# A change to a kernel

A Trainium2 kernel in raw Bass. Each change is traced through the code before it is run; then its result is given, and at the end why.

## The inputs

The reference program's inputs, by name, type and shape:

~~~text
x: float32 [16, 256, 256]
ctx_1024: float32 [16, 77, 256]
g_xattn: float32 [1]
g_ffn: float32 [1]
L0_xattn_ln1_g: float32 [256]
L0_xattn_ln1_b: float32 [256]
L0_xattn_ln2_g: float32 [256]
L0_xattn_ln2_b: float32 [256]
L0_xattn_Wq: float32 [256, 1024]
L0_xattn_Wkv: float32 [256, 2048]
L0_xattn_Wo: float32 [1024, 256]
L0_ffn_router_w: float32 [256, 16]
L0_ffn_router_bias: float32 [16]
L0_ffn_expert_gate_w: float32 [15, 256, 128]
L0_ffn_expert_up_w: float32 [15, 256, 128]
L0_ffn_expert_down_w: float32 [15, 128, 256]
L0_ffn_conv_w: float32 [128, 256, 3]
L0_ffn_shared_up_w: float32 [256, 128]
L0_ffn_shared_down_w: float32 [128, 256]
~~~

## The kernel

This version passes the check below. Parts that the changes do not touch are left out, as marked.

~~~python
from contextlib import ExitStack
import concourse.bass as bass
from concourse import mybir
F32 = mybir.dt.float32
F32R = mybir.dt.float32r
ACT = mybir.ActivationFunctionType
ALU = mybir.AluOpType
AX = mybir.AxisListType
P = 128
HALF = P // 2
def build(nc, x, ctx_in, g_xattn, g_ffn, ln1_g, ln1_b, ln2_g, ln2_b, Wq, Wkv, Wo,
          router_w, router_bias, gate_w, up_w, down_w, conv_w, sh_up, sh_down, out):
    B, SQ, D = x.shape
    SC = ctx_in.shape[1]
    INNER = Wq.shape[1]
    DH = HALF
    H = INNER // DH
    PAIRS = H // 2
    KD = D // P
    QT = SQ // P
    NT = B * QT
    SKV = SQ + SC
    SKVE = SKV + SKV % 2
    KT = [(i * P, min(P, SKV - i * P)) for i in range((SKV + P - 1) // P)]
    NKT = len(KT)
    EPS = 1e-5
    SCALE = 1.0 / float(DH) ** 0.5
    assert NKT == 3 and KD == 2 and QT == 2
    with ExitStack() as keep:
        X = keep.enter_context(nc.sbuf_tensor("X", [P, NT, D], F32))
        ident = keep.enter_context(nc.sbuf_tensor("ident", [P, P], F32))
        tanh_g = keep.enter_context(nc.sbuf_tensor("tanh_g", [P, 2], F32))
        h_stats = keep.enter_context(nc.sbuf_tensor("h_stats", [P, NT, 6], F32))
# ... lines 34 to 47 stand in the diff
    I = gate_w.shape[2]
    KS_ = conv_w.shape[2]
    PAD = KS_ - 1
    U32 = mybir.dt.uint32
    I32 = mybir.dt.int32
    assert I == P and NT * E == 512
    with ExitStack() as c:
        def sb(name, shape, dt=F32):
            return c.enter_context(nc.sbuf_tensor(name, shape, dt))
        def sem(name):
            return c.enter_context(nc.semaphore(name))
        def banks(name, n):
            return [c.enter_context(nc.psum_tensor(f"{name}{i}", [P, 512], F32)) for i in range(n)]
        w_gu = sb("w_gu", [P, NE, KD, 2, I])
        w_dn = sb("w_dn", [P, NE, D])
        conv_raw = sb("conv_raw", [P, D, KS_])
        w_cv = sb("w_cv", [P, KS_, KD, I])
        w_su = sb("w_su", [P, KD, I])
# ... lines 66 to 72 stand in the diff
        h_rstd = sb("h_rstd", [P, NT])
        h_eps = sb("h_eps", [P, NT])
        h_half = sb("h_half", [P, NT])
        act_sh = sb("act_sh", [P, 2, SQ])
        gated = sb("gated", [P, 2, SQ])
        logits = sb("logits", [P, NT, E])
# ... lines 79 to 84 stand in the diff
        left = sb("left", [P, NT, E])
        z_sum = sb("z_sum", [P, NT])
        e2 = sb("e2", [P, NT])
        den = sb("den", [P, NT])
# ... lines 89 to 91 left out
        w_id = sb("w_id", [P, 3, NT])
        hot = sb("hot", [P, 3, NT, E])
        scan = sb("scan", [P, 2, NT, E])
        count = sb("count", [P, 4, E])
        count_i = sb("count_i", [P, E], I32)
        slot = sb("slot", [P, NT, E])
        slot_f = sb("slot_f", [P, 2, NT])
        slot_i = sb("slot_i", [P, 2, NT], U32)
# ... lines 100 to 106 stand in the diff
        heT = sb("heT", [P, 2, I])
        ys = sb("ys", [P, 4, D])
        yg = sb("yg", [P, 4, 2, D])
        pt = banks("pt", 2)
        pg = banks("pg", 2)
        ph = banks("ph", 2)
        py = banks("py", 2)
# ... lines 114 to 117 left out
        bconsts = sem("bconsts")
# ... lines 119 to 122 left out
        hid_kept = sem("hid_kept")
# ... lines 124 to 127 left out
        rows_back = sem("rows_back")
        t2_full = sem("t2_full")
        hT2_ready = sem("hT2_ready")
        down_full = sem("down_full")
        shared_added = sem("shared_added")
        gu_full = sem("gu_full")
        silu_done = sem("silu_done")
        gated_ready = sem("gated_ready")
        logits_full = sem("logits_full")
        logits_read = sem("logits_read")
        route = sem("route")
# ... lines 139 to 148 stand in the diff
        heT_full = sem("heT_full")
        heT_ready = sem("heT_ready")
        ey_full = sem("ey_full")
        ey_ready = sem("ey_ready")
        ys_out = [sem(f"ys_out{i}") for i in range(4)]
        yg_in = [sem(f"yg_in{i}") for i in range(4)]
        identity_added = sem("identity_added")
        first_added = sem("first_added")
        route_step = sem("route_step")
        ex_ready = sem("ex_ready")
        final = sem("final")
        stored = sem("stored")
        OFF = 4 * E
        def pipeline(eng, step, tiles, lags, unroll, peeled, tail=0):
            for s_ in range(peeled):
                step(s_, s_ % unroll, [0 <= s_ - n < tiles for n in range(lags)])
            assert (tiles - peeled - tail) % unroll == 0 and peeled % unroll == 0
            with eng.Fori(0, (tiles - peeled - tail) // unroll) as i:
                for u in range(unroll):
                    step(peeled + unroll * i + u, u, [True] * lags)
            for s_ in range(tiles - tail, tiles + lags - 1):
                step(s_, s_ % unroll, [0 <= s_ - n < tiles for n in range(lags)])
        def router_pass(eng, step):
            pipeline(eng, step, B, 3, 2, 4, tail=2)
# ... lines 173 to 179 stand in the diff
            return t[:, bass.ds(bt, 1), :].rearrange("p a d -> p (a d)")
        block = c.enter_context(nc.Block())
        @block.sync
        def _(sp):
            sp.dma_start(conv_raw[:], conv_w).then_inc(conv_in, 16)
            sp.dma_start(w_su[:], sh_up.rearrange("(k p) i -> p k i", p=P)).then_inc(misc_in, 16)
            sp.dma_start(w_sd[:], sh_down).then_inc(misc_in, 16)
            sp.dma_start(w_rt[:], router_w.rearrange("(k p) e -> p k e", p=P)).then_inc(misc_in, 16)
            sp.dma_start(bias[:], router_bias.partition_broadcast(P)).then_inc(misc_in, 16)
            for k in range(KD):
                rows = slice(k * P, (k + 1) * P)
                sp.dma_start(w_gu[:, :, k, 0, :], gate_w[:, rows, :].rearrange("e p i -> p e i")).then_inc(exp_in, 16)
                sp.dma_start(w_gu[:, :, k, 1, :], up_w[:, rows, :].rearrange("e p i -> p e i")).then_inc(exp_in, 16)
            sp.dma_start(w_dn[:], down_w.rearrange("e i d -> i e d")).then_inc(exp_in, 16)
            sp.wait_ge(scattered, 16 * 2 * NT)
            def load(i, u):
                sp.dma_start(xs[:, u], slots_x[bass.ds(i * P, P), :]).then_inc(xs_in[u], 16)
            for i in range(4):
                load(i, i)
# ... lines 199 to 221 stand in the diff
            pool.tensor_tensor(h_rstd[:], h_mv[:, :, 1], h_eps[:], ALU.add).then_inc(h_std, 1)
            pool.wait_ge(h_std, 1)
            for tiles in (slice(0, 4 * QT), slice(4 * QT, NT)):
# ... lines 225 to 251 stand in the diff
                    nc.scalar.activation(hT[:, u, :, PAD:PAD + SQ],
# ... lines 253 to 263 stand in the diff
                        act.wait_ge(gu_full, s_ - 1)
                    nc.scalar.activation(hT[:, u, :, PAD:PAD + SQ],
                                         pt[u][:].rearrange("p (k t) -> p k t", k=KD), ACT.Copy).then_inc(hT2_ready, 1)
                    if not isinstance(s_, int) or s_ + 1 < B:
                        rows_again(s_ + 1, (u + 1) % 2)
                if live[1]:
                    v = (u - 1) % 2
                    act.wait_ge(gu_full, s_)
                    if known(s_ - 2):
                        act.wait_ge(gated_ready, s_ - 2)
                    nc.scalar.activation(act_sh[:, v, :], pg[v][:, 0:SQ], ACT.Silu).then_inc(silu_done, 1)
            shared_pass(act, shared_step)
            def step(s_, u, live):
                if live[1]:
                    v = (u - 1) % 2
                    act.wait_ge(egu_full, s_)
                    if known(s_ - 2):
                        act.wait_ge(he_ready, s_ - 2)
                    nc.scalar.activation(act_e[:, v, :], pg[v][:, 0:I], ACT.Silu).then_inc(esilu, 1)
                if live[2]:
                    v = u % 2
                    act.wait_ge(heT_full, s_ - 1)
# ... lines 286 to 306 stand in the diff
                                      tap_bank[j][:, 0:KD * I].rearrange("p (k i) -> p k i", k=KD)
                                      ).then_inc(cv_ready, 1)
            dve.wait_ge(misc_in, 16 * 4)
            def router_step(s_, u, live):
                if live[0]:
                    if known(s_ - 1):
                        dve.wait_ge(hid_kept, s_ - 1)
# ... lines 314 to 316 left out
                    for t in range(QT):
                        n = QT * s_ + t
                        last = ts(h_row[:, u, t, :], rows_of(X, n), rows_of(h_mv, n)[:, 0:1],
                                  h_rstd[:, bass.ds(n, 1)], ALU.subtract, ALU.mult)
                    last.then_inc(hid_ready, 1)
                if live[2]:
                    dve.wait_ge(logits_full, s_ - 1)
                    tt(logits[:, bass.ds(QT * (s_ - 2), QT), :],
                       ph[u][:, 0:QT * E].rearrange("p (t e) -> p t e", t=QT),
                       bias[:].unsqueeze(1).to_broadcast([P, QT, E]), ALU.add).then_inc(logits_read, 1)
# ... lines 327 to 329 left out
            def then(ins):
                steps[0] += 1
                ins.then_inc(route_step, 1)
                dve.wait_ge(route_step, steps[0])
# ... lines 334 to 337 left out
            dve.wait_ge(logits_read, B)
            dve.wait_ge(hid_kept, B)
# ... lines 340 to 348 left out
            tt(hot[:, 2], hot[:, 0], hot[:, 1], ALU.add).then_inc(route, 1)
# ... lines 350 to 363 left out
            then(nc.vector.tensor_copy(count[:, 1, :], count_i[:]))
            a, b_, d = 1, 2, 1
            while d < E:
                nc.vector.tensor_copy(count[:, b_, 0:d], count[:, a, 0:d])
                then(tt(count[:, b_, d:E], count[:, a, d:E], count[:, a, 0:E - d], ALU.add))
# ... lines 369 to 378 stand in the diff
            for i in range(2):
# ... lines 380 to 421 stand in the diff
            then(nc.vector.tensor_reduce(z_sum[:], ex[:], AX.X, ALU.add))
            then(nc.vector.scalar_tensor_tensor(den[:], z_sum[:], 1e-6, e2[:], ALU.mult, ALU.add))
            then(ts(den[:], den[:], 1.0, None, ALU.add))
            then(nc.vector.reciprocal(w_top[:, 0, :], den[:]))
            then(ts(w_top[:, 0, :], w_top[:, 0, :], tanh_g[:, 1:2], None, ALU.mult))
            then(tt(w_top[:, 1, :], w_top[:, 0, :], e2[:], ALU.mult))
            then(ts(w_id[:, 0:2, :], choice[:], float(E - 1 - OFF), None, ALU.is_equal))
# ... lines 429 to 451 stand in the diff
            for j in range(KS_):
                for k in range(KD):
                    last = nc.tensor.transpose(tap_bank[j][:, k * I:(k + 1) * I],
# ... lines 455 to 461 stand in the diff
                for t in range(QT):
                    for k in range(KD):
                        last = nc.tensor.transpose(pt[u][:, k * SQ + t * P:k * SQ + (t + 1) * P],
                                                   h_row[:, u, t, k * P:(k + 1) * P], ident[:])
                last.then_inc(full, 1)
            def router_step(s_, u, live):
# ... lines 468 to 472 left out
                if live[1]:
# ... lines 474 to 477 left out
                    for t in range(QT):
                        for k in range(KD):
                            last = nc.tensor.matmul(ph[v][:, t * E:(t + 1) * E],
                                                    hT[:, v, k, PAD + t * P:PAD + (t + 1) * P], w_rt[:, k, :],
                                                    start=(k == 0), stop=(k == KD - 1))
                    last.then_inc(logits_full, 1)
            router_pass(pe, router_step)
            def shared_step(s_, u, live):
                if live[0]:
                    pe.wait_ge(rows_back, s_ + 1)
                    if known(s_ - 1):
                        pe.wait_ge(hT2_ready, s_ - 1)
                    transposes(u, t2_full)
                if live[1]:
                    v = (u - 1) % 2
                    pe.wait_ge(hT2_ready, s_)
                    if known(s_ - 2):
                        pe.wait_ge(gated_ready, s_ - 2)
                    taps = [(k, j) for k in range(KD) for j in range(KS_)]
                    for n, (k, j) in enumerate(taps):
                        nc.tensor.matmul(pg[v][:, 0:SQ], w_cv[:, j, k, :], hT[:, v, k, j:j + SQ],
                                         start=(n == 0), stop=(n == len(taps) - 1))
                    for k in range(KD):
                        last = nc.tensor.matmul(pg[v][:, SQ:2 * SQ], w_su[:, k, :], hT[:, v, k, PAD:PAD + SQ],
                                                start=(k == 0), stop=(k == KD - 1))
                    last.then_inc(gu_full, 1)
                if isinstance(s_, int) and s_ == 1:
                    pe.wait_ge(route, 1)
                    flat = hot[:, 2].rearrange("p t e -> p (t e)")
                    nc.tensor.matmul(py[0][:], tri[:], flat, start=True, stop=True)
                    nc.tensor.matmul(py[1][:], all_ones[:], flat, start=True, stop=True).then_inc(rank_full, 1)
                if live[2]:
                    pe.wait_ge(gated_ready, s_ - 1)
                    if known(s_ - 3):
                        pe.wait_ge(shared_added, s_ - 3)
                    for t in range(QT):
                        last = nc.tensor.matmul(py[u][:, t * D:(t + 1) * D], gated[:, u, t * P:(t + 1) * P], w_sd[:],
# ... lines 515 to 521 stand in the diff
            def fetch_expert(tile, r):
                pe.reg_load(expert_reg[r], tile_e[0:1, bass.ds(tile, 1)])
            def expert_of(r):
                return pe.snap(expert_reg[r], min_val=0, max_val=NE - 1)
            fetch_expert(0, 0)
# ... lines 527 to 537 stand in the diff
                    e = expert_of((u - 1) % 4)
                    pe.wait_ge(xT_ready, s_)
                    if known(s_ - 2):
                        pe.wait_ge(he_ready, s_ - 2)
                    for k in range(KD):
                        last = nc.tensor.matmul(pg[v][:, 0:2 * I], xT[:, v, k * P:(k + 1) * P],
                                                w_gu[:, bass.ds(e, 1), k].rearrange("p a g i -> p (a g i)"),
# ... lines 545 to 551 stand in the diff
                    if known(s_ - 3):
                        pe.wait_ge(heT_ready, s_ - 3)
                    nc.tensor.transpose(ph[v][:, 0:I], he[:, v, :], ident[:]).then_inc(heT_full, 1)
                if live[3]:
                    v = (u - 3) % 2
                    e = expert_of((u - 3) % 4)
                    pe.wait_ge(heT_ready, s_ - 2)
                    if known(s_ - 4):
                        pe.wait_ge(ey_ready, s_ - 4)
                    nc.tensor.matmul(py[v][:, 0:D], heT[:, v, :],
                                     w_dn[:, bass.ds(e, 1), :].rearrange("p a d -> p (a d)"),
                                     start=True, stop=True).then_inc(ey_full, 1)
            routed_tiles(pe, step)
def attention(nc, X, h_stats, ident, tanh_g, x, ctx_in, g_xattn, g_ffn, ln1_g, ln1_b, ln2_g, ln2_b,
              Wq, Wkv, Wo, slots_x, s):
    B, SQ, D, SC, INNER, DH, H, PAIRS, KD, QT, SKV, SKVE, KT, NKT, EPS, SCALE = (
# ... lines 568 to 576 left out
    with ExitStack() as c:
        def sb(name, shape, dt=F32):
            return c.enter_context(nc.sbuf_tensor(name, shape, dt))
        def sem(name):
            return c.enter_context(nc.semaphore(name))
        def banks(name, n):
            return [c.enter_context(nc.psum_tensor(f"{name}{i}", [P, 512], F32)) for i in range(n)]
        wq = sb("wq", [P, 2, KD, INNER], F32R)
        wkv = sb("wkv", [P, 2, KD, 2 * INNER], F32R)
        wo = sb("wo", [P, PAIRS, D])
        stage = sb("stage", [P, 2, INNER])
        gb = sb("gb", [P, 4, KD])
        ones = sb("ones", [P, DH])
# ... lines 590 to 596 stand in the diff
        mv = sb("mv", [P, 2, QT + 1, 2])
        rstd = sb("rstd", [P, 2, QT + 1])
        lT32 = sb("lT32", [P, KD, SKVE])
        lT = sb("lT", [P, 2, 2, KD, SKVE], F32R)
        KS = sb("KS", [P, RING, 2, 2, SKVE], F32R)
        QS = sb("QS", [P, RING, 2, 2, SQ], F32R)
# ... lines 603 to 607 left out
        OT = sb("OT", [P, 2, SQ])
# ... lines 609 to 626 left out
        zeros_set = sem("zeros_set")
# ... lines 628 to 687 left out
        def pipeline(eng, step):
            def written_out(n):
                bb = n // UNROLL * 2
                step(bb, n - PAIRS * bb, lambda lag: 0 <= n - lag < N)
            for n in range(UNROLL):
                written_out(n)
            with eng.Fori(0, (N - 2 * UNROLL) // UNROLL) as i:
                for u in range(UNROLL):
                    step(2 * i + 2, u, lambda lag: True)
            for n in range(N - UNROLL, N + LAG_Y + 2):
                written_out(n)
        def exists(b):
            return not isinstance(b, int) or b < B
        def known(v):
            return not isinstance(v, int) or v >= 1
        block = c.enter_context(nc.Block())
        @block.sync
        def _(sp):
            sp.dma_start(ctx_t[0:SC, :], ctx_in[0]).then_inc(ctx_loaded, 16)
            rows = x.rearrange("b (q p) d -> p (b q) d", p=P)
            first = slice(0, 2 * QT)
            sp.dma_start(X[:, first, :], rows[:, first, :]).then_inc(x_in, 16)
# ... lines 710 to 713 left out
            for i, (w, k, n) in enumerate(pieces):
                if i >= 2:
                    sp.wait_ge(w_lo, i - 1)
                sp.dma_start(stage[:, i % 2, :], w[k * P:(k + 1) * P, n * INNER:(n + 1) * INNER]
                             ).then_inc(w_in[i % 2], 16)
            sp.dma_start(wo[:], Wo.rearrange("(q p) d -> p q d", p=P)).then_inc(wo_in, 16)
            for q in range(1, 4):
                part = slice(q * B // 4 * QT if q > 1 else 2 * QT, (q + 1) * B // 4 * QT)
                sp.dma_start(X[:, part, :], rows[:, part, :]).then_inc(x_rest, 16)
            sp.wait_ge(zeros_set, 1)
            def step(bb, u, has):
                r = u % RING
                if has(0):
                    sp.wait_ge(q_hi, PAIRS * bb + u + 1)
                    sp.dma_start(QS[HALF:P, r, 0, 0].bitcast(F32), QS[0:HALF, r, 0, 0].bitcast(F32)
                                 ).then_inc(q_dup[r], 16)
                    sp.dma_start(QS[0:HALF, r, 1, 0].bitcast(F32), QS[HALF:P, r, 1, 0].bitcast(F32)
                                 ).then_inc(q_dup[r], 16)
                b = bb + u // PAIRS
                if u % PAIRS < CLEARED and exists(b):
                    sp.dma_start(slots_x[bass.ds((CLEARED * b + u % PAIRS) * P, P), :], zeros[:]
                                 ).then_inc(slots_clear, 16)
                if u % PAIRS == 6 and exists(b + 2):
                    sp.wait_ge(ctx_used, b + 2)
                    sp.dma_start(ctx_t[0:SC, :], ctx_in[bass.ds(b + 2, 1)].rearrange("a s d -> (a s) d")
                                 ).then_inc(ctx_loaded, 16)
            sp.wait_ge(ctx_used, 1)
            sp.dma_start(ctx_t[0:SC, :], ctx_in[1]).then_inc(ctx_loaded, 16)
            pipeline(sp, step)
            sp.wait_ge(slots_clear, 16 * CLEARED * B)
        @block.gpsimd
        def _(pool):
            pool.memset(ident[:], 0.0).then_inc(consts, 1)
            pool.memset(ones[:], 1.0).then_inc(consts, 1)
            pool.memset(neg_half[:], -0.5).then_inc(consts, 1)
            pool.memset(eps[:], EPS).then_inc(consts, 1)
            pool.memset(mv[:].rearrange("p a t s -> p (a t s)"), 1.0).then_inc(consts, 1)
            pool.memset(lT32[:, :, SKV:SKVE], 0.0).then_inc(consts, 1)
            pool.wait_ge(consts, 1)
            pool.affine_select(out=ident[:], in_=ident[:], compare_op=ALU.not_equal, fill=1.0, base=0,
                               pattern=[[-1, P]], channel_multiplier=1).then_inc(tables, 1)
            pool.memset(zeros[:], 0.0).then_inc(zeros_set, 1)
            pool.wait_ge(consts, 6)
            def inv_std(j, which, n):
                pool.wait_ge(ln_dve, 2 * j + 1 + which)
                pool.tensor_tensor(rstd[:, which, 0:n], mv[:, which, 0:n, 1], eps[:, 0:n], ALU.add
                                   ).then_inc(ln_rstd, 1)
                pool.wait_ge(ln_rstd, 4 * j + 2 * which + 1)
                pool.tensor_tensor(rstd[:, which, 0:n], rstd[:, which, 0:n], neg_half[:, 0:n], ALU.pow
                                   ).then_inc(ln_rstd, 1)
            def step(bb, u, has):
                b, p = bb + u // PAIRS, u % PAIRS
                if has(LAG_AV):
                    m, v = PAIRS * bb + u - LAG_AV, (u - LAG_AV) % 2
                    for i in range(NKT):
                        _, _, free, value = filled("S", NKT * PAIRS, bb, NKT * (u - LAG_AV) + i)
                        pool.wait_ge(free, value + 1)
                    if known(m - 1):
                        pool.wait_ge(ov_full, m - 1)
                    total = prob_sum[:, v, :].rearrange("p (h q) -> p h q", h=2)
                    pool.tensor_tensor(total, probs[:, v, 0:2, 0:SQ], probs[:, v, 0:2, SQ:2 * SQ], ALU.add
                                       ).then_inc(summed, 1)
                    pool.wait_ge(summed, 2 * m + 1)
                    kn = KT[2][1]
                    pool.tensor_tensor(prob_sum[0:kn, v, :], prob_sum[0:kn, v, :], probs[0:kn, v, 2, :], ALU.add
                                       ).then_inc(summed, 1)
                if p < 2 and exists(b + 1) and exists(b):
                    inv_std(b + 1, p, QT + 1 - p)
# ... lines 782 to 785 left out
        def _(act):
            act.dma_start(tanh_g[:, 0:1], g_xattn.partition_broadcast(P)).then_inc(gate_in, 16)
            act.dma_start(tanh_g[:, 1:2], g_ffn.partition_broadcast(P)).then_inc(gate_in, 16)
            hi = [wq[:, 0, k, :] for k in range(KD)] + \
                 [wkv[:, 0, k, n * INNER:(n + 1) * INNER] for n in range(2) for k in range(KD)]
            for i, w in enumerate(hi):
                act.wait_ge(w_in[i % 2], 16 * (i // 2 + 1))
                nc.scalar.activation(w, stage[:, i % 2, :], ACT.Copy).then_inc(w_hi, 1)
# ... lines 794 to 796 left out
            def step(bb, u, has):
# ... lines 798 to 815 left out
                if has(0):
                    n, bank, _, _ = filled("K", PAIRS, bb, u)
                    act.wait_ge(pj_full, n + 1)
                    for half in range(2):
                        rows = slice(half * HALF, (half + 1) * HALF)
                        last = copy(KS[rows, r, half, :, :],
# ... lines 822 to 840 left out
        def _(dve):
            tt = nc.vector.tensor_tensor
# ... lines 843 to 847 left out
            def layer_norm(j, part, v):
# ... lines 849 to 862 left out
                if part == 1:
# ... lines 864 to 870 left out
                    for t in range(QT):
                        last = nc.vector.bn_stats(stats[:, t, :], z[:, t, :])
# ... lines 873 to 875 left out
                    for t in range(QT):
                        last = nc.vector.bn_aggr(mv[:, 1, t, :], stats[:, t, :])
                    last.then_inc(ln_dve, 1)
                if part == 2:
                    dve.wait_ge(ln_rstd, 4 * j + 4)
                    for t in range(QT):
                        last = nc.vector.tensor_scalar(z[:, t, :], z[:, t, :], mv[:, 1, t, 0:1],
# ... lines 883 to 917 left out
            def step(bb, u, has):
# ... lines 919 to 933 left out
                if (u - done - 1) % PAIRS == 0 and has(LAG_Y + 1):
                    j = bb + (u - done - 1) // PAIRS
                    dve.wait_ge(y_full, PAIRS * (j + 1))
                    for t in range(QT):
                        row = X[:, bass.ds(QT * j + t, 1), :].rearrange("p a d -> p (a d)")
                        last = nc.vector.scalar_tensor_tensor(row, yb[:, t * D:(t + 1) * D], tanh_g[:, 0:1], row,
# ... lines 940 to 968 left out
        def _(pe):
            mm = nc.tensor.matmul
            def split3(out, lhs, rhs):
                for k in range(KD):
                    for i, (a, r) in enumerate(((0, 0), (0, 1), (1, 0))):
                        last = mm(out, lhs(a, k), rhs(r, k), start=(k == 0 and i == 0),
# ... lines 975 to 984 left out
            def step(bb, u, has):
                b, p, r, w = bb + u // PAIRS, u % PAIRS, u % RING, (u // PAIRS) % 2
                first = isinstance(bb, int) and bb == 0 and u == 0
                def scores(i):
# ... lines 989 to 994 left out
                    for half in range(2):
# ... lines 996 to 999 left out
                        last = mm(o, KS[:, m, head, 1, k0:k0 + kn], QS[:, m, head, 1, :], start=False, stop=True)
# ... lines 1001 to 1023 left out
                if has(LAG_AV):
# ... lines 1025 to 1042 left out
                    for half in range(2):
                        last = mm(ov[half * HALF:(half + 1) * HALF, SQ:2 * SQ], ones[:],
# ... lines 1045 to 1067 left out
                if has(LAG_ROW):
# ... lines 1069 to 1073 left out
                    for qt in range(QT):
                        last = nc.tensor.transpose(bank[0:2, qt * P:(qt + 1) * P],
# ... lines 1076 to 1079 left out
                if has(LAG_Y):
# ... lines 1081 to 1086 left out
                    for t in range(QT):
                        last = mm(yb[:, t * D:(t + 1) * D], OT[:, v, t * P:(t + 1) * P], wo[:, q, :],
# ... lines 1089 to 1110 left out
~~~

## The check

Each version is built for the chip and then run in the instruction-level simulator with its race detector on. The run must end, and the outputs must be finite and agree with the reference within bounds. A version can fail by a data race, a semaphore race, a deadlock, NaN or inf, wrong values, a read of memory that it has not written, or a refusal by the build. The simulator fills memory that was never written with NaN and refuses most reads of bytes that still belong to an earlier tile.

## Change 1, to the kernel above

~~~diff
--- before.py
+++ after.py
@@ -34,14 +34,14 @@
         E = router_w.shape[1]
         TILES = (2 * B * SQ + E * (P - 1)) // P
         TILES += TILES % 2
-        slots_x = nc.dram_tensor("slots_x", (TILES * P, D), F32, kind="Internal").ap()
-        slots_y = nc.dram_tensor("slots_y", (TILES * P, D), F32, kind="Internal").ap()
+        slots_x = nc.dram_tensor("slots_x", (TILES * P, D + 1), F32, kind="Internal").ap()
+        routed_y = nc.dram_tensor("routed_y", (1 + 2 * B * SQ, D), F32, kind="Internal").ap()
         attention(nc, X, h_stats, ident, tanh_g, x, ctx_in, g_xattn, g_ffn, ln1_g, ln1_b, ln2_g, ln2_b,
                   Wq, Wkv, Wo, slots_x, locals())
         experts(nc, X, h_stats, ident, tanh_g, router_w, router_bias, gate_w, up_w, down_w, conv_w,
-                sh_up, sh_down, slots_x, slots_y, out, locals())
+                sh_up, sh_down, slots_x, routed_y, out, locals())
 def experts(nc, X, h_stats, ident, tanh_g, router_w, router_bias, gate_w, up_w, down_w, conv_w,
-            sh_up, sh_down, slots_x, slots_y, out, s):
+            sh_up, sh_down, slots_x, routed_y, out, s):
     B, SQ, D, KD, QT, NT, EPS, E, TILES = (
         s[n] for n in "B SQ D KD QT NT EPS E TILES".split())
     NE = gate_w.shape[0]
@@ -66,7 +66,7 @@
         w_sd = sb("w_sd", [P, D])
         w_rt = sb("w_rt", [P, KD, E])
         bias = sb("bias", [P, E])
-        hid = sb("hid", [P, NT, D])
+        hid = sb("hid", [P, NT, D + 1])
         hT = sb("hT", [P, 2, KD, PAD + SQ])
         h_row = sb("h_row", [P, 2, QT, D])
         h_mv = sb("h_mv", [P, NT, 2])
@@ -79,6 +79,8 @@
         tri = sb("tri", [P, P])
         all_ones = sb("all_ones", [P, P])
         e_iota = sb("e_iota", [P, E])
+        second_half = sb("second_half", [P, NT])
+        pool_carrier = sb("pool_carrier", [P, 1])
         t_iota = sb("t_iota", [1, TILES])
         ex = sb("ex", [P, NT, E])
         eq = sb("eq", [P, NT, E])
@@ -100,7 +102,8 @@
         ge = sb("ge", [1, TILES, E])
         tile_f = sb("tile_f", [1, TILES])
         tile_e = sb("tile_e", [1, TILES], I32)
-        xs = sb("xs", [P, 4, D])
+        xs = sb("xs", [P, 4, D + 1])
+        goes_to = sb("goes_to", [P, 8], U32)
         xT = sb("xT", [P, 2, D])
         act_e = sb("act_e", [P, 2, I])
         he = sb("he", [P, 2, I])
@@ -139,10 +142,14 @@
         route_exp = sem("route_exp")
         rank_full = sem("rank_full")
         routed = sem("routed")
+        tiles_known = sem("tiles_known")
+        carried = sem("carried")
         scattered = sem("scattered")
         xs_in = [sem(f"xs_in{i}") for i in range(4)]
         xT_full = sem("xT_full")
         xT_ready = sem("xT_ready")
+        goes_ready = sem("goes_ready")
+        second_rows = sem("second_rows")
         egu_full = sem("egu_full")
         esilu = sem("esilu")
         he_ready = sem("he_ready")
@@ -173,7 +180,7 @@
         def shared_pass(eng, step):
             pipeline(eng, step, B, 3, 2, 4, tail=2)
         def routed_tiles(eng, step):
-            pipeline(eng, step, TILES, 4, 4, 8)
+            pipeline(eng, step, TILES, 4, 8, 8)
         def known(v):
             return not isinstance(v, int) or v >= 1
         def rows_of(t, bt):
@@ -199,23 +206,36 @@
             with sp.Fori(0, TILES // 4 - 1) as q:
                 for u in range(4):
                     sp.wait_ge(xT_full, 4 * q + u + 1)
+                    sp.wait_ge(goes_ready, 4 * q + u + 1)
                     load(4 * q + u + 4, u)
+            for u in range(4):
+                sp.wait_ge(ys_out[u], 16 * (TILES // 4))
+            results = routed_y[1:, :].rearrange("(i t p) d -> p t i d", i=2, p=P)
+            def load_results(t):
+                sp.dma_start(yg[:, t % 4], results[:, t]).then_inc(yg_in[t % 4], 16)
+            for t in range(4):
+                load_results(t)
             for t in range(NT):
                 sp.wait_ge(final, t + 1)
+                if t + 4 < NT:
+                    load_results(t + 4)
                 sp.dma_start(out.rearrange("b (q p) d -> p (b q) d", p=P)[:, t, :], X[:, t, :]).then_inc(stored, 16)
             sp.wait_ge(stored, 16 * NT)
         @block.gpsimd
         def _(pool):
             pool.memset(tri[:], 1.0).then_inc(bconsts, 1)
             pool.memset(all_ones[:], 1.0).then_inc(bconsts, 1)
+            pool.memset(second_half[:], float(NT * P)).then_inc(bconsts, 1)
             pool.memset(h_eps[:], EPS).then_inc(bconsts, 1)
             pool.memset(h_half[:], -0.5).then_inc(bconsts, 1)
             pool.memset(hT[:].rearrange("p a k t -> p (a k) t")[:, :, 0:PAD], 0.0).then_inc(bconsts, 1)
             pool.iota(e_iota[:], [[1, E]], base=-OFF, channel_multiplier=0,
                       allow_small_or_imprecise_dtypes=True).then_inc(bconsts, 1)
+            pool.iota(hid[:, :, D:D + 1], [[P, NT]], base=1, channel_multiplier=1,
+                      allow_small_or_imprecise_dtypes=True).then_inc(second_rows, 1)
             pool.iota(t_iota[:], [[P, TILES]], base=0, channel_multiplier=0,
                       allow_small_or_imprecise_dtypes=True).then_inc(bconsts, 1)
-            pool.wait_ge(bconsts, 7)
+            pool.wait_ge(bconsts, 8)
             pool.affine_select(out=tri[:], in_=tri[:], compare_op=ALU.is_gt, fill=0.0, base=0,
                                pattern=[[1, P]], channel_multiplier=-1).then_inc(btables, 1)
             pool.wait_ge(h_var, 1)
@@ -225,27 +245,33 @@
                 pool.tensor_tensor(h_rstd[:, tiles], h_rstd[:, tiles], h_half[:, tiles], ALU.pow).then_inc(h_std, 1)
             pool.wait_ge(hid_kept, B)
             pool.wait_ge(routed, 1)
-            for t in range(NT):
-                for i in range(2):
+            for i in range(2):
+                if i == 1:
+                    pool.wait_ge(scattered, 16 * NT)
+                    pool.tensor_tensor(hid[:, :, D], hid[:, :, D], second_half[:], ALU.add).then_inc(second_rows, 1)
+                pool.wait_ge(second_rows, i + 1)
+                for t in range(NT):
                     pool.indirect_dma_start(
                         out=slots_x, out_offset=bass.IndirectOffsetOnAxis(ap=slot_i[:, i, t:t + 1], axis=0),
                         in_=hid[:, t, :], in_offset=None).then_inc(scattered, 16)
-            for u in range(4):
-                pool.wait_ge(ys_out[u], 16 * (TILES // 4))
-            for t in range(NT):
-                if t >= 4:
-                    pool.wait_ge(final, t - 3)
-                for i in range(2):
+            def step(s_, u, live):
+                if live[3]:
+                    tile8 = (u - 3) % 8
+                    pool.wait_ge(ey_ready, s_ - 2)
+                    pool.wait_ge(goes_ready, s_ - 2)
+                    if known(s_ - 3):
+                        pool.wait_ge(carried, s_ - 3)
+                    pool.tensor_tensor(pool_carrier[:], h_eps[:, 0:1], h_eps[:, 0:1], ALU.add).then_inc(carried, 1)
                     pool.indirect_dma_start(
-                        out=yg[:, t % 4, i, :], out_offset=None, in_=slots_y,
-                        in_offset=bass.IndirectOffsetOnAxis(ap=slot_i[:, i, t:t + 1], axis=0)
-                        ).then_inc(yg_in[t % 4], 16)
+                        out=routed_y, out_offset=bass.IndirectOffsetOnAxis(ap=goes_to[:, tile8:tile8 + 1], axis=0),
+                        in_=ys[:, tile8 % 4, :], in_offset=None).then_inc(ys_out[tile8 % 4], 16)
+            routed_tiles(pool, step)
         @block.scalar
         def _(act):
             def router_step(s_, u, live):
                 if live[0]:
                     act.wait_ge(hid_ready, s_ + 1)
-                    nc.scalar.activation(hid[:, bass.ds(QT * s_, QT), :], h_row[:, u], ACT.Copy).then_inc(hid_kept, 1)
+                    nc.scalar.activation(hid[:, bass.ds(QT * s_, QT), 0:D], h_row[:, u], ACT.Copy).then_inc(hid_kept, 1)
                     act.wait_ge(t_full, s_ + 1)
                     if known(s_ - 1):
                         act.wait_ge(logits_full, s_ - 1)
@@ -253,11 +279,15 @@
                                          pt[u][:].rearrange("p (k t) -> p k t", k=KD), ACT.Copy).then_inc(hT_ready, 1)
             router_pass(act, router_step)
             def rows_again(b, u):
-                nc.scalar.activation(h_row[:, u], hid[:, bass.ds(QT * b, QT), :], ACT.Copy).then_inc(rows_back, 1)
+                nc.scalar.activation(h_row[:, u], hid[:, bass.ds(QT * b, QT), 0:D], ACT.Copy).then_inc(rows_back, 1)
             act.wait_ge(hid_kept, B)
             act.wait_ge(logits_full, B)
             rows_again(0, 0)
             def shared_step(s_, u, live):
+                if isinstance(s_, int) and s_ == 2:
+                    act.wait_ge(ex_ready, 1)
+                    nc.scalar.activation(ex[:], ex[:], ACT.Exp).then_inc(route_exp, 1)
+                    nc.scalar.activation(e2[:], e2[:], ACT.Exp).then_inc(route_exp, 1)
                 if live[0]:
                     act.wait_ge(t2_full, s_ + 1)
                     if known(s_ - 1):
@@ -286,21 +316,14 @@
                     if known(s_ - 3):
                         act.wait_ge(ey_full, s_ - 3)
                     nc.scalar.activation(heT[:, v, :], ph[v][:, 0:I], ACT.Copy).then_inc(heT_ready, 1)
-                if live[3]:
-                    r = (u - 3) % 4
-                    act.wait_ge(ey_ready, s_ - 2)
-                    act.dma_start(slots_y[bass.ds((s_ - 3) * P, P), :], ys[:, r, :]).then_inc(ys_out[r], 16)
             routed_tiles(act, step)
-            act.wait_ge(ex_ready, 1)
-            nc.scalar.activation(ex[:], ex[:], ACT.Exp).then_inc(route_exp, 1)
-            nc.scalar.activation(e2[:], e2[:], ACT.Exp).then_inc(route_exp, 1)
         @block.vector
         def _(dve):
             tt, ts = nc.vector.tensor_tensor, nc.vector.tensor_scalar
             for t in range(NT):
                 last = nc.vector.bn_aggr(h_mv[:, t, :], h_stats[:, t, :])
             last.then_inc(h_var, 1)
-            dve.wait_ge(bconsts, 7)
+            dve.wait_ge(bconsts, 8)
             for j in range(KS_):
                 dve.wait_ge(cv_full, j + 1)
                 nc.vector.tensor_copy(w_cv[:, j, :, :],
@@ -369,10 +392,6 @@
                 a, b_, d = b_, a, 2 * d
             ends = count[:, a, :]
             then(tt(count[:, 3, :], ends, count[:, 0, :], ALU.subtract))
-            then(tt(ge[:], count[0:1, a, :].unsqueeze(1).to_broadcast([1, TILES, E]),
-                    t_iota[:].unsqueeze(2).to_broadcast([1, TILES, E]), ALU.is_le))
-            then(nc.vector.tensor_reduce(tile_f[:], ge[:], AX.X, ALU.add))
-            then(ts(tile_e[:], tile_f[:], float(NE - 1), None, ALU.min))
             then(tt(slot[:], in_tile, scan[:, cur], ALU.add))
             then(tt(slot[:], slot[:], over_t(count[:, 3, :]), ALU.add))
             then(tt(slot[:], of_tile, slot[:], ALU.subtract))
@@ -380,42 +399,6 @@
                 then(tt(eq[:], hot[:, i], slot[:], ALU.mult))
                 then(nc.vector.tensor_reduce(slot_f[:, i, :], eq[:], AX.X, ALU.add))
             ts(slot_i[:], slot_f[:], -1.0, None, ALU.mult).then_inc(routed, 1)
-            def shared_step(s_, u, live):
-                if live[1]:
-                    v = (u - 1) % 2
-                    dve.wait_ge(silu_done, s_)
-                    if known(s_ - 2):
-                        dve.wait_ge(down_full, s_ - 2)
-                    tt(gated[:, v, :], pg[v][:, SQ:2 * SQ], act_sh[:, v, :], ALU.mult).then_inc(gated_ready, 1)
-                if live[2]:
-                    dve.wait_ge(down_full, s_ - 1)
-                    for t in range(QT):
-                        row = rows_of(X, QT * (s_ - 2) + t)
-                        last = nc.vector.scalar_tensor_tensor(row, py[u][:, t * D:(t + 1) * D], tanh_g[:, 1:2], row,
-                                                              ALU.mult, ALU.add)
-                    last.then_inc(shared_added, 1)
-            shared_pass(dve, shared_step)
-            def step(s_, u, live):
-                if live[0]:
-                    v = u % 2
-                    dve.wait_ge(xT_full, s_ + 1)
-                    if known(s_ - 1):
-                        dve.wait_ge(egu_full, s_ - 1)
-                    nc.vector.tensor_copy(xT[:, v, :], pt[v][:, 0:D]).then_inc(xT_ready, 1)
-                if live[1]:
-                    v = (u - 1) % 2
-                    dve.wait_ge(esilu, s_)
-                    if known(s_ - 2):
-                        dve.wait_ge(heT_full, s_ - 2)
-                    tt(he[:, v, :], pg[v][:, I:2 * I], act_e[:, v, :], ALU.mult).then_inc(he_ready, 1)
-                if live[3]:
-                    v, r = (u - 3) % 2, (u - 3) % 4
-                    dve.wait_ge(ey_full, s_ - 2)
-                    turns = 16 * ((s_ - 3) // 4) if isinstance(s_, int) else 4 * (s_ - u - (0 if u == 3 else 4))
-                    if known(turns):
-                        dve.wait_ge(ys_out[r], turns)
-                    nc.vector.tensor_copy(ys[:, r, :], py[v][:, 0:D]).then_inc(ey_ready, 1)
-            routed_tiles(dve, step)
             tt(e2[:], best[:, 1, :], best[:, 0, :], ALU.subtract)
             tt(ex[:], logits[:], over_e(best[:, 0, :]), ALU.subtract).then_inc(ex_ready, 1)
             dve.wait_ge(route_exp, 2)
@@ -429,23 +412,64 @@
             then(tt(w_id[:, 0:2, :], w_id[:, 0:2, :], w_top[:], ALU.mult))
             tt(w_top[:], w_top[:], w_id[:, 0:2, :], ALU.subtract)
             then(tt(w_id[:, 2, :], w_id[:, 0, :], w_id[:, 1, :], ALU.add))
+            then(tt(ge[:], count[0:1, a, :].unsqueeze(1).to_broadcast([1, TILES, E]),
+                    t_iota[:].unsqueeze(2).to_broadcast([1, TILES, E]), ALU.is_le))
+            then(nc.vector.tensor_reduce(tile_f[:], ge[:], AX.X, ALU.add))
+            ts(tile_e[:], tile_f[:], float(NE - 1), None, ALU.min).then_inc(tiles_known, 1)
+            def shared_step(s_, u, live):
+                if live[1]:
+                    v = (u - 1) % 2
+                    dve.wait_ge(silu_done, s_)
+                    if known(s_ - 2):
+                        dve.wait_ge(down_full, s_ - 2)
+                    tt(gated[:, v, :], pg[v][:, SQ:2 * SQ], act_sh[:, v, :], ALU.mult).then_inc(gated_ready, 1)
+                    for t in range(QT):
+                        n = QT * (s_ - 1) + t
+                        last = nc.vector.scalar_tensor_tensor(rows_of(X, n), rows_of(hid, n)[:, 0:D],
+                                                              w_id[:, 2, bass.ds(n, 1)], rows_of(X, n),
+                                                              ALU.mult, ALU.add)
+                    last.then_inc(identity_added, 1)
+                if live[2]:
+                    dve.wait_ge(down_full, s_ - 1)
+                    dve.wait_ge(identity_added, s_ - 1)
+                    for t in range(QT):
+                        row = rows_of(X, QT * (s_ - 2) + t)
+                        last = nc.vector.scalar_tensor_tensor(row, py[u][:, t * D:(t + 1) * D], tanh_g[:, 1:2], row,
+                                                              ALU.mult, ALU.add)
+                    last.then_inc(shared_added, 1)
+            shared_pass(dve, shared_step)
+            def step(s_, u, live):
+                if live[0]:
+                    v = u % 2
+                    dve.wait_ge(xT_full, s_ + 1)
+                    if known(s_ - 1):
+                        dve.wait_ge(egu_full, s_ - 1)
+                    nc.vector.tensor_copy(xT[:, v, :], pt[v][:, 0:D]).then_inc(xT_ready, 1)
+                    nc.vector.tensor_copy(goes_to[:, u:u + 1], xs[:, u % 4, D:D + 1]).then_inc(goes_ready, 1)
+                if live[1]:
+                    v = (u - 1) % 2
+                    dve.wait_ge(esilu, s_)
+                    if known(s_ - 2):
+                        dve.wait_ge(heT_full, s_ - 2)
+                    tt(he[:, v, :], pg[v][:, I:2 * I], act_e[:, v, :], ALU.mult).then_inc(he_ready, 1)
+                if live[3]:
+                    v, r = (u - 3) % 2, (u - 3) % 4
+                    dve.wait_ge(ey_full, s_ - 2)
+                    turns = 16 * ((s_ - 3) // 4) if isinstance(s_, int) else 4 * (s_ - 3 - r)
+                    if known(turns):
+                        dve.wait_ge(ys_out[r], turns)
+                    nc.vector.tensor_copy(ys[:, r, :], py[v][:, 0:D]).then_inc(ey_ready, 1)
+            routed_tiles(dve, step)
             def add(t, i):
                 return nc.vector.scalar_tensor_tensor(X[:, t, :], yg[:, t % 4, i, :], w_top[:, i, t:t + 1],
                                                       X[:, t, :], ALU.mult, ALU.add)
-            def add_identity(t):
-                return nc.vector.scalar_tensor_tensor(X[:, t, :], hid[:, t, :], w_id[:, 2, t:t + 1], X[:, t, :],
-                                                      ALU.mult, ALU.add)
-            dve.wait_ge(shared_added, B)
-            for t in range(NT + 2):
+            for t in range(NT + 1):
                 if t < NT:
-                    add_identity(t).then_inc(identity_added, 1)
-                if 1 <= t < NT + 1:
-                    dve.wait_ge(identity_added, t)
-                    dve.wait_ge(yg_in[(t - 1) % 4], 32 * ((t - 1) // 4 + 1))
-                    add(t - 1, 0).then_inc(first_added, 1)
-                if t >= 2:
-                    dve.wait_ge(first_added, t - 1)
-                    add(t - 2, 1).then_inc(final, 1)
+                    dve.wait_ge(yg_in[t % 4], 16 * (t // 4 + 1))
+                    add(t, 0).then_inc(first_added, 1)
+                if t:
+                    dve.wait_ge(first_added, t)
+                    add(t - 1, 1).then_inc(final, 1)
         @block.tensor
         def _(pe):
             pe.wait_ge(conv_in, 16)
@@ -455,7 +479,7 @@
                                                conv_raw[:, k * P:(k + 1) * P, j], ident[:])
                 last.then_inc(cv_full, 1)
             pe.wait_ge(misc_in, 16 * 4)
-            pe.wait_ge(bconsts, 7)
+            pe.wait_ge(bconsts, 8)
             pe.wait_ge(btables, 1)
             pe.wait_ge(cv_ready, KS_)
             def transposes(u, full):
@@ -515,7 +539,7 @@
                                                 start=True, stop=True)
                     last.then_inc(down_full, 1)
             shared_pass(pe, shared_step)
-            pe.wait_ge(routed, 1)
+            pe.wait_ge(tiles_known, 1)
             pe.wait_ge(shared_added, B)
             pe.wait_ge(exp_in, 16 * (2 * KD + 1))
             expert_reg = [pe.alloc_register(f"expert{i}") for i in range(4)]
@@ -527,11 +551,11 @@
             def step(s_, u, live):
                 if live[0]:
                     v = u % 2
-                    pe.wait_ge(xs_in[u], (16 * (s_ // 4 + 1)) if isinstance(s_, int) else 4 * (s_ - u + 4))
+                    pe.wait_ge(xs_in[u % 4], 16 * (s_ // 4 + 1) if isinstance(s_, int) else 4 * (s_ - u % 4 + 4))
                     if known(s_ - 1):
                         pe.wait_ge(xT_ready, s_ - 1)
                     for k in range(KD):
-                        last = nc.tensor.transpose(pt[v][:, k * P:(k + 1) * P], xs[:, u, k * P:(k + 1) * P], ident[:])
+                        last = nc.tensor.transpose(pt[v][:, k * P:(k + 1) * P], xs[:, u % 4, k * P:(k + 1) * P], ident[:])
                     last.then_inc(xT_full, 1)
                 if live[1]:
                     v = (u - 1) % 2
@@ -545,7 +569,7 @@
                                                 start=(k == 0), stop=(k == KD - 1))
                     last.then_inc(egu_full, 1)
                 if live[0] and known(s_):
-                    fetch_expert(s_, u)
+                    fetch_expert(s_, u % 4)
                 if live[2]:
                     v = u % 2
                     pe.wait_ge(he_ready, s_ - 1)
@@ -590,7 +614,7 @@
         neg_half = sb("neg_half", [P, 4])
         eps = sb("eps", [P, 4])
         carrier = sb("carrier", [P, 1])
-        zeros = sb("zeros", [P, D])
+        zeros = sb("zeros", [P, D + 1])
         ctx_t = sb("ctx_t", [P, D])
         z = sb("z", [P, QT + 1, D])
         stats = sb("stats", [P, QT + 1, 6])
~~~

### Trace

1. Hunks in order.
- `slots_x` grows to `D + 1` columns; `slots_y` becomes `routed_y`, `1 + 2*B*SQ` rows.
- `hid`, `xs` and `zeros` grow to `D + 1`; new `second_half`, `pool_carrier`, `goes_to` [P, 8] U32.
- New semaphores `tiles_known`, `carried`, `goes_ready`, `second_rows`.
- `routed_tiles` unroll 4 becomes 8.
- SP: `goes_ready` wait before each `xs` reload; plain loads of `yg` after `ys_out`.
- Pool: one more memset (`bconsts` 8), iota into `hid[:, :, D]`, scatter split by `i`, per-tile scatter of `ys` into `routed_y`.
- ACT: `hid` sliced `0:D`; both Exp move to shared step 2; the `slots_y` store goes.
- DVE: weights move ahead of the shared pass, `ge`/`tile_e` move behind the weights; identity add moves into it; `goes_to` copy; shorter final loop.
- PE: waits on `tiles_known`; `u % 4` indices.

2. Sizes. `KD == 2` gives D = 256, and SQ = 256. The printed inputs, with `B, SQ, D = x.shape`, give B = 16. With B = 16: NT = 32, E = 16, TILES = (8192 + 16·127)//128 = 79, made 80. The unroll assert needs (80 − 8) % 8 = 0, which holds. The old assert asked only for a multiple of 4, so B = 32 (E = 8, TILES = (16384 + 1016)//128 = 135 → 136, 128 % 8 = 0) also holds. SBUF growth is a few hundred bytes per partition.

3. `bconsts`. Incrementers: `tri`, `all_ones`, `second_half`, `h_eps`, `h_half`, `hT` pad, `e_iota`, `t_iota`, 8 in all. The new iota increments `second_rows`. All three waits read 8, the full count.

4. The id column. The iota writes 1 + p + 128·t into `hid[p, t, D]`, at most 4096, exact in fp32. `pool.wait_ge(second_rows, 1)` precedes the `i = 0` scatters and is the Pool-to-Pool wait before the add. Can the add overwrite the column under a running scatter? `pool.wait_ge(scattered, 16 * NT)` stands before any `i = 1` DMA is issued, so 512 is the full count of the 32 issued DMAs. `second_half` is covered by `bconsts` 8. After the add, ids run 4097 to 8192. `results = routed_y[1:]` as `(i t p)` puts token (i, t, p) at row 1 + 4096·i + 128·t + p, the same number. ACT writes only `0:D` of `hid`, disjoint bytes from the iota.

5. `xs` reload against the new DVE read. SP waits `xT_full` and `goes_ready` at 4q + u + 1 before loading tile 4q + u + 4 into slot u; `goes_ready` = n + 1 is tile n's copy. The DVE read of `xs[:, u % 4, D]` follows `dve.wait_ge(xT_full, s_ + 1)`, and PE raised that after `xs_in`. PE's value in the loop: s_ = 13, u = 5 gives 4·(13 − 1 + 4) = 64 = 16·(3 + 1). Both directions are ordered.

6. `goes_to` ring of 8. DVE writes slot s % 8 at step s; Pool's scatter of tile n reads slot n % 8 after `goes_ready` ≥ n + 1. Can tile 8's write hit slot 0 while tile 0's scatter still reads it? DVE step 7 handles tile 4 with r = 0, `turns` = 16, and waits `ys_out[0] >= 16`, the completion of tile 0's scatter. Step 8 comes after that wait. In the loop, s_ = 16, u = 0: r = 1, tile 13, 4·(16 − 3 − 1) = 48 = 16·(13//4). The next write of a slot is always behind the wait for the scatter eight tiles back, through step s − 1's wait on tile s − 8. Each `ys_out[r]` has one DMA in flight, since `ey_ready` for tile n + 4 needs tile n's 16.

7. Padding rows. `slots_x` is cleared from `zeros`, now `D + 1` wide and memset whole, so an unused slot carries id 0. The value of `CLEARED` is left out; only the width changes here. Every padding row therefore scatters to `routed_y` row 0. There are 80·128 − 8192 = 2048 such rows, over many tiles. Two questions follow.
Within one DMA: the Trainium skill, "DMA: Bandwidth & Descriptors", warns that a repeated destination index keeps one writer's data. Row 0 is excluded by `routed_y[1:, :]`, so the value is never read.
Across DMAs: is the scatter of tile n + 1 ordered after that of tile n? Its waits are `ey_ready` ≥ n + 2, `goes_ready` ≥ n + 2, and `carried` ≥ n + 1. `carried` comes from a `tensor_tensor` into `pool_carrier`, issued before the DMA, and says nothing about DMA completion. `ey_ready` ≥ n + 2 implies only `ys_out` of tile n − 3. The same page states that DMAs on one queue are not ordered without the completion wait. Trailing tiles that are all padding write row 0 of `routed_y` from adjacent, unordered DMAs.

8. How much weight step 7 carries. The `slot_i` scatters into `slots_x` share `out=slots_x` unordered in the passing code, but their rows are unique, so they are no precedent for a shared row. With 16 experts, the used tiles number at most 79 and about 72 on even routing, so several adjacent trailing tiles are all zero ids. The overlap is real write-after-write on DRAM bytes [0, 1024) of `routed_y`. The Trainium skill does not say how the race detector treats the destination of an indirect DMA.

9. SP tail. `ys_out[u]` ≥ 16·20 = 320 is the full count, so every token row is written before `load_results`. Reload of `yg[:, t % 4]` waits `final` ≥ t + 1, which is `add(t, 1)`. `add(t, 0)` precedes it through `first_added`. One DMA per tile gives `yg_in` 16·(t//4 + 1). At t = 32 only `add(31, 1)` runs, `final` = 32.

10. Moved Exp and deadlock. ACT at shared step 2 waits `ex_ready`. DVE raises it after `routed`, which needs `rank_full` from PE step 1, which needs `hT2_ready` 1 (ACT step 0), `rows_back` 2 (ACT step 0) and `route`. None needs ACT step 2, and step 2 is peeled, so `s_` is an int. DVE then waits `route_exp` 2; ACT reaches step 2 after step 1, which needs `t2_full` 2 and `gu_full` 1 only. No cycle. `e2` is written by a DVE op without an increment, one instruction before the `ex_ready` op; that pair is unchanged.

11. Identity add. `w_id[:, 2]` is closed by `then(...)`. `w_top` has no own increment but is followed by the `then` waits. The write to X at step s (batch s − 1) is followed at step s + 1 by `identity_added` ≥ s. X's earlier DVE reads in the router pass lie behind `hid_kept` B. The removed `dve.wait_ge(shared_added, B)` guarded X before the final adds; order survives through PE's `shared_added` B wait, then `xT_full`. `tiles_known` covers `tile_e` for PE's `reg_load`. Column `0:D` of `hid` is only read by DVE, ACT and the scatters.

12. Weighing. Counts, indices and wait chains close in steps 2 to 6 and 9 to 11; no build refusal shows. The one unordered pair is the row-0 writes of adjacent scatters in step 7, present on every schedule once two of any four consecutive tiles hold padding. No printed line orders them, and values stay right because row 0 is not read. The forecast is a data race on `routed_y` row 0, with a pass as the alternative if the detector does not follow indirect destinations.

Verdict before the run: it fails with a data race (chance of passing: 42 in 100).

### Result

The version failed with a data race.

~~~text
RaceCondition: Single-core race (core 0)
WRITE(routed_y) without proper synchronization with prior op WRITE(routed_y) that updates ys_out0 to 112, but this WRITE only waited on ys_out0 >= 96. Both are SDMA packets (numbered per (queue, engine) ring, over the whole run, in the order their producers registered them): prior is packets on SWDGE queue 0 (qPoolDynamic) engines 8,9,10,11,12,13,14,15 (#88 on engine 0); current is packets on SWDGE queue 0 (qPoolDynamic) engines 0,1,2,3,4,5,6,7,8,9,10,11,12,13,14,15 (#90 on engine 0): the two DMAs spray these bytes over their engines differently (or the simulator does not know which engine mov [cut]
Prior Instruction I-7887 :  PL DMACopy out=[dt.float32@routed_y_set:[[256, 8193], [1, 256]]] in=[dt.float32@ys_set:[[1024, 128], [1, 256]], dt.uint32@goes_to_set:[[8, 128], [1, 1]], R[Pool_last_index_7885]] queue=qPoolDynamic mode=Copy oob_is_err=True cce_op=AluOpType.bypass single_packet=False ant_dge_precooked=False  update:S[ys_out0]+=16
Current Instruction I-7905 :  PL DMACopy out=[dt.float32@routed_y_set:[[256, 8193], [1, 256]]] in=[dt.float32@ys_set+512:[[1024, 128], [1, 256]], dt.uint32@goes_to_set+2:[[8, 128], [1, 1]], R[Pool_last_index_7903]] queue=qPoolDynamic mode=Copy oob_is_err=True cce_op=AluOpType.bypass single_packet=False ant_dge_precooked=False  update:S[ys_out2]+=16
~~~

## Trying a fix

Step 7 found it: padding ids all name row 0 of `routed_y`. Prior updates `ys_out0` to 112 (tile 24); current, updating `ys_out2`, is tile 26, covered only to 96 (tile 20). The explanation is cut. Padding needs one row per in-flight slot, chosen where `goes_to` is written.

~~~diff
--- before.py
+++ after.py
@@ -36,5 +36,5 @@
         TILES += TILES % 2
         slots_x = nc.dram_tensor("slots_x", (TILES * P, D + 1), F32, kind="Internal").ap()
-        routed_y = nc.dram_tensor("routed_y", (1 + 2 * B * SQ, D), F32, kind="Internal").ap()
+        routed_y = nc.dram_tensor("routed_y", (4 + 2 * B * SQ, D), F32, kind="Internal").ap()
         attention(nc, X, h_stats, ident, tanh_g, x, ctx_in, g_xattn, g_ffn, ln1_g, ln1_b, ln2_g, ln2_b,
                   Wq, Wkv, Wo, slots_x, locals())
@@ -211,5 +211,5 @@
             for u in range(4):
                 sp.wait_ge(ys_out[u], 16 * (TILES // 4))
-            results = routed_y[1:, :].rearrange("(i t p) d -> p t i d", i=2, p=P)
+            results = routed_y[4:, :].rearrange("(i t p) d -> p t i d", i=2, p=P)
             def load_results(t):
                 sp.dma_start(yg[:, t % 4], results[:, t]).then_inc(yg_in[t % 4], 16)
@@ -232,5 +232,5 @@
             pool.iota(e_iota[:], [[1, E]], base=-OFF, channel_multiplier=0,
                       allow_small_or_imprecise_dtypes=True).then_inc(bconsts, 1)
-            pool.iota(hid[:, :, D:D + 1], [[P, NT]], base=1, channel_multiplier=1,
+            pool.iota(hid[:, :, D:D + 1], [[P, NT]], base=4, channel_multiplier=1,
                       allow_small_or_imprecise_dtypes=True).then_inc(second_rows, 1)
             pool.iota(t_iota[:], [[P, TILES]], base=0, channel_multiplier=0,
@@ -446,5 +446,5 @@
                         dve.wait_ge(egu_full, s_ - 1)
                     nc.vector.tensor_copy(xT[:, v, :], pt[v][:, 0:D]).then_inc(xT_ready, 1)
-                    nc.vector.tensor_copy(goes_to[:, u:u + 1], xs[:, u % 4, D:D + 1]).then_inc(goes_ready, 1)
+                    ts(goes_to[:, u:u + 1], xs[:, u % 4, D:D + 1], float(u % 4), None, ALU.max).then_inc(goes_ready, 1)
                 if live[1]:
                     v = (u - 1) % 2
~~~

Padding of tile n now lands in row n % 4, and real ids from 4 to 8195 pass the maximum unchanged. Tiles that share a padding row are four apart, and `ey_ready` carries the wait on the earlier scatter's `ys_out`. No count moves, and the table grows by three rows. Duplicates inside one DMA remain, in rows never read. The risks are the new `ALU.max` form and a later fault that the stopped run hid. Chance of passing: 82 in 100.

The patched version passed the check.

The pass confirms that, with padding going to row `n % 4`, the checker finds no unordered scatter and no later fault that the stopped run hid; the patched version was not run on a chip. The patch cures the overlap between DMAs without a new wait, and gives up only three more rows of `routed_y`. Duplicates inside one DMA stay, in unread rows. That padding rows are cleared rests on the left-out `CLEARED`.

## Why change 1 failed

The Trainium skill, "DMA: Bandwidth & Descriptors", has the rule: only the completion semaphore orders a DMA's writes after those of an earlier DMA. Before the change the same `ys_out` waits sufficed, because each store had its own `slots_y` rows, `(s_ - 3) * P`. By the code only the checker objects to row 0, since `routed_y[1:, :]` leaves it unread; what two overlapping scatters do there was not tried on a chip.

The trace in hindsight. Step 7 decided it and holds: a shared id 0, and a wait chain reaching only four tiles back. Step 8's "about 72 on even routing" is loose: exactly even routing fills 8192/128 = 64 tiles, and 72 supposes last tiles that are half full on average; either count leaves trailing padding tiles. Steps 7 and 8 looked to trailing all-padding tiles; the reported pair is tiles 24 and 26, which step 12's "two of any four consecutive tiles" covers. The result agrees with step 2's B = 16, since 8193 rows give the same, and it shows that the detector reports on indirect destinations, which step 8 left open. Step 7 rested on the left-out `CLEARED`, step 8's unique `slot_i` rows on partly left-out slot arithmetic, and step 10 on an unprinted `rank_full` wait. The trace named no second fault, and the patched version showed none.

To carry over. When a store to per-tile rows becomes an indirect scatter, work out which index padding entries carry; if several DMAs in flight share one dump row, a buffer-reuse wait some tiles back does not order those writes.
